# A change to a kernel

A Trainium2 kernel in raw Bass. Each change is traced through the code before it is run; then its result is given, and at the end why.

## The inputs

From the reference program:

~~~python
kernel_name = 'mk_conv_attn_hybrid_d2_conv_nchw256_r4_57004c'
~~~

The reference program's inputs, by name, type and shape:

~~~text
x: float32 [8, 64, 56, 56]
L0_conv_weight: float32 [64, 576]
L1_attn_Wq: float32 [64, 64]
L1_attn_bq: float32 [64]
L1_attn_Wk: float32 [64, 64]
L1_attn_bk: float32 [64]
L1_attn_Wv: float32 [64, 64]
L1_attn_bv: float32 [64]
L1_ffn_gate_w: float32 [64, 16]
L1_ffn_gate_b: float32 [16]
L1_ffn_w1: float32 [16, 64, 128]
L1_ffn_w2: float32 [16, 64, 128]
L1_ffn_w3: float32 [16, 128, 64]
~~~

## The kernel

This version passes the check below. Parts that the changes do not touch are left out, as marked.

~~~python
import concourse.bass as bass
from concourse import mybir
from contextlib import ExitStack
f32 = mybir.dt.float32
f32r = mybir.dt.float32r
i32 = mybir.dt.int32
u32 = mybir.dt.uint32
ALU = mybir.AluOpType
ACT = mybir.ActivationFunctionType
AX = mybir.AxisListType
BATCHES, CHANNELS, SIDE = 8, 64, 56
TOKENS = SIDE * SIDE
ROWS = 8
CHUNK = ROWS * SIDE
CHUNKS = TOKENS // CHUNK
ALL = BATCHES * CHUNKS
TILE = 112
PER = CHUNK // TILE
TILES = TOKENS // TILE
# ... lines 20 to 22 left out
EXPERTS, HIDDEN, TOP = 16, 128, 2
SLOTS = 128
SORTED_MOST = TOP * TOKENS // SLOTS + EXPERTS - 1
SLICE = -(-SORTED_MOST // CHUNKS)
PAIRS = SLICE // 2
SORTED_TILES = SLICE * CHUNKS
DIGIT = EXPERTS.bit_length() - 1
LAST_PAIRS = -(-(SORTED_MOST - SLICE * (CHUNKS - 1)) // 2)
ALL_PAIRS = PAIRS * (CHUNKS - 1) + LAST_PAIRS
FX_PARTS = ((0, 3), (3, PAIRS))
# ... lines 33 to 53 stand in the diff
GROUP = 4
Z_AFTER = 2
PROBS = 6
SHIFT = 26
# ... lines 58 to 63 stand in the diff
    def __call__(self, instruction, apart=False):
        instruction.then_inc(self.sem, 1)
        self.count += 1
        (wait_apart if apart else type(self.engine).wait_ge)(self.engine, self.sem, ONE + self.start + self.count)
class At:
    def __init__(self, u, c):
        self.u, self.c, self.static = u, c, isinstance(c, int)
        self.n = CHUNKS * u + c
        self.attends = 0 <= u < BATCHES
        self.ahead = self.attends and not (u == BATCHES - 1 and self.static and c == CHUNKS - 1)
# ... lines 74 to 113 stand in the diff
    sorted_x = [scratch(f"sorted_x{p}", (2 * ALL_PAIRS * SLOTS, 2 * CHANNELS)) for p in range(2)]
    sorted_y = [scratch(f"sorted_y{p}", (2 * ALL_PAIRS * SLOTS, CHANNELS)) for p in range(2)]
    kept = scratch("kept", (ALL, TILE, PER * CHANNELS))
    x_v = x.rearrange("b c h w -> b c (h w)")
    out_v = out.rearrange("b c h w -> b c (h w)")
    ctx = ExitStack()
    with ctx:
        def sb(name, shape, dt=f32):
            return ctx.enter_context(nc.sbuf_tensor(name, shape, dt))
# ... lines 123 to 126 left out
        before = sb("before", [TILE, TILE])
# ... lines 128 to 143 left out
        w12 = [sb(f"w12_{part}", [128, EXPERTS, 2 * HIDDEN], f32r) for part in ("hi", "lo")]
        w3s = sb("w3s", [HIDDEN, EXPERTS, CHANNELS])
# ... lines 146 to 151 left out
            sb(f"gn_{n}", [128, 1]) for n in ("mean", "d", "q", "e", "var", "rstd", "bias")]
# ... lines 153 to 174 left out
        xn2 = sb("xn2", [TILE, TILES, 2, CHANNELS], f32r)
# ... lines 176 to 182 left out
        gates = sb("gates", [TILE, 4, 2, TILES])
# ... lines 184 to 198 left out
        slot = sb("slot", [TILE, 4, TOP, TILES], u32)
        fx = sb("fx", [SLOTS, SLICE, 2, CHANNELS])
        fxT = sb("fxT", [128, 2 * SLOTS], f32r)
        th = sb("th", [SLOTS, 2, HIDDEN])
# ... lines 203 to 215 stand in the diff
        ps_m = [pb(f"ps_m{i}", [128, 512]) for i in range(2)]
        ps_o = pb("ps_o", [128, 512])
        ps_x = pb("ps_x", [128, 512])
# ... lines 219 to 221 left out
        names = """weights_in w12_in w_twice wt_done wt_ready aug_link aug_ready qk_prod_done qk_hi_ready qk_ready consts pool_chain
            w12_link w12_ready image_in w3_in x_st_in stats_done gn_link gn_mean_ready gn_mean_done gn_dev_ready gn_var_done
            gn_var_ready gn_rstd_ready gn_scale_ready xh_in xg_ready border_ready
            conv_done xconv_ready tt_done tok_ready ln_link ln_var ln_rstd xn_link xn_ready xt_done
            q_done q_ready k_ready
            qa_ready max_done max_red maxneg_ready shiftT_done shift_ready s_done p_ready pv_done
# ... lines 228 to 235 stand in the diff
        def cols(c):
            return bass.ds(c * CHUNK, CHUNK)
        def tiles(c):
            return bass.ds(c * PER, PER)
# ... lines 240 to 246 left out
        def _(sp):
            sp.wait_ge(started, 1)
# ... lines 249 to 260 left out
            for half in range(2):
                sp.dma_start(gate_s[64 * half:64 * half + 64, :], gate_w).then_inc(s["weights_in"], 16)
            def load_halo(b, c, count):
                wait_apart(sp, s["xconv_ready"], ONE + count)
                for half in range(2):
                    rows = halo(At(b - 1, c), half)
                    first = c * ROWS - 1 + half + rows.start
# ... lines 268 to 270 left out
                for half in range(2):
                    sp.dma_start(x_now[64 * half:64 * half + 64, :],
                                 x_v[b, :, bass.ds(c * CHUNK + half * (CHUNK // 2), CHUNK // 2)]).then_inc(s["xh_in"], 16)
            def load_slice(at, part):
                nxt = At(at.next_u, at.next_c) if at.static else None
                active, b, c, count = (at.active("experts"), at.batch("experts"), at.chunk("experts") + 1, PAIRS) \
                    if nxt is None else \
                    (nxt.active("experts"), nxt.batch("experts"), nxt.chunk("experts"), nxt.pair_count())
# ... lines 279 to 295 stand in the diff
                    wait_apart(sp, s["stats_done"], ONE + n)
# ... lines 297 to 307 stand in the diff
                    load_halo(0, 0, 0)
                if at.u == -1:
                    for pair in [at.c, at.c + 1] if at.static and at.c == CHUNKS - 1 else [at.c]:
                        wait_apart(sp, s["w12_ready"], ONE + pair)
                        for half in range(2):
                            for m, w in enumerate((w1, w2)):
                                sp.dma_start((th, up)[m][64 * half:64 * half + 64],
                                             w[bass.ds(pair * 2, 2)].rearrange("e c h -> c e h")).then_inc(s["w12_in"], 16)
                if at.active("post"):
                    r = at.index("post")
                    wait_apart(sp, s["o_used"], ONE + r + 1)
                    sp.dma_start(kept[bass.ds(r, 1)].rearrange("a p c -> (a p) c"),
                                 t_now[:].rearrange("p a c -> p (a c)")).then_inc(s["t_out_dma"], 16)
                if at.active("pre") and following is not None:
# ... lines 322 to 356 stand in the diff
            chain = Link(pool, s["pool_chain"], 0)
            chain(g.memset(ident[:], 0.0))
# ... lines 359 to 384 left out
            chain(g.memset(wk_a[:, 0, 0:1], 0.0))
            chain(g.memset(w_out[:], 0.0))
# ... lines 387 to 427 stand in the diff
            def norm2(at):
# ... lines 429 to 437 stand in the diff
            iterations(pool, body)
        @block.scalar
        def _(act):
            a = nc.scalar
            act.wait_ge(started, 1)
            def normed(at):
                n = at.index("pre")
                act.wait_ge(s["gn_scale_ready"], ONE + at.batch("pre") + 1)
# ... lines 446 to 455 left out
                a.activation(tok_held[:], tok[:, tiles(at.c), :], ACT.Copy).then_inc(s["held"], 1)
            def tokens(at):
                n = at.index("pre")
                if at.attends:
                    act.wait_ge(s["held"], ONE + at.n + 1)
# ... lines 461 to 464 left out
            def turned(at):
                n = at.index("pre")
                act.wait_ge(s["xt_done"], ONE + n + 1)
                a.activation(k_a[at.batch("pre") % 2][:, cols(at.c)], ps_y[:, 0:CHUNK], ACT.Copy).then_inc(s["k_ready"], 1)
            def turned2(at):
# ... lines 470 to 473 left out
            def gate_exp(at):
                r = at.index("post")
# ... lines 476 to 483 stand in the diff
            def expert(at, name, pair):
                f = at.pairs_before() + pair
                if name == "fx":
                    act.wait_ge(s["fx_t_done"], ONE + f + 1)
                    act.wait_ge(s["h_done"], ONE + f)
                    a.activation(fxT[:], ps_z[:, 0:2 * SLOTS], ACT.Copy).then_inc(s["fxT_ready"], 1)
# ... lines 490 to 496 stand in the diff
                    act.wait_ge(s["y_done"], ONE + f)
                    a.activation(hidT[:], (ps_z if at.attends else ps_m[0])[:, 0:2 * SLOTS], ACT.Copy).then_inc(s["ht_ready"], 1)
# ... lines 499 to 510 stand in the diff
                    .then_inc(s["qa_ready"], 1)
            def next_shift(n):
                wait_apart(act, s["shiftT_done"], ONE + n + 1)
# ... lines 514 to 519 stand in the diff
                        a.activation(prob[(at.n * TILES + i) % PROBS][:], ps_s[i % 2][0:TILE, 0:CHUNK], ACT.Exp).then_inc(s["p_ready"], 1)
                    if i == Z_AFTER and at.active("post"):
                        act.wait_ge(s["pv_done"], ONE + at.index("post") * TILES + TILES)
                        act.wait_ge(s["outp_done"], ONE + at.index("post"))
                        a.activation(z_s[:], ps_o[:, 0:CHUNK], ACT.Copy).then_inc(s["z_ready"], 1)
# ... lines 525 to 533 stand in the diff
                        next_shift(at.n + 1)
                if at.u == -1 and at.static and at.c == CHUNKS - 1:
                    next_queries(0)
                    next_shift(0)
            iterations(act, body)
        @block.vector
        def _(dve):
# ... lines 541 to 582 left out
            def stats(at):
# ... lines 584 to 624 left out
            def norm1(at):
                n = at.index("pre")
                dve.wait_ge(s["tok_ready"], ONE + n + 1)
                layer_norm(Link(dve, s["ln_link"], n * 5), tok[:, tiles(at.c), :], "ln_var", ln_c, ln_s)
# ... lines 629 to 639 left out
            def next_queries(n):
                dve.wait_ge(s["qa_ready"], ONE + n + 1)
                here = bass.ds(n % 2, 1)
# ... lines 643 to 654 left out
            def attended(at):
# ... lines 656 to 658 left out
                dve.wait_ge(s["held"], ONE + r + 1)
# ... lines 660 to 668 left out
            def norm2(at):
                r = at.index("post")
                dve.wait_ge(s["o_used"], ONE + r + 1)
# ... lines 672 to 679 stand in the diff
                link(v.tensor_tensor(ln2_c[:], ln2_c[:], ln2_s[:, 3, :].unsqueeze(2).to_broadcast([TILE, PER, CHANNELS]),
                                     ALU.mult))
                link(v.tensor_copy(hi, ln2_c[:]))
                v.tensor_tensor(lo, ln2_c[:], hi.bitcast(f32), ALU.subtract).then_inc(s["r_xn_ready"], 1)
            def gate(at):
                r, b, here = at.index("post"), at.batch("post"), tiles(at.chunk("post"))
                dve.wait_ge(s["logit_done"], ONE + r + 1)
                link = Link(dve, s["r_link"], r * 4)
                v.tensor_tensor(logit[:], ps_y[0:TILE, 0:PER * EXPERTS].rearrange("p (t e) -> p t e", e=EXPERTS),
                                gate_bb[:].unsqueeze(1).to_broadcast([TILE, PER, EXPERTS]), ALU.add)\
                    .then_inc(s["logit_used"], 1)
                wait_apart(dve, s["logit_used"], ONE + r + 1)
# ... lines 692 to 704 left out
            def gates_of(at):
                r, b, here = at.index("post"), at.batch("post"), tiles(at.chunk("post"))
# ... lines 707 to 725 left out
                v.tensor_tensor(flat3(upto), flat3(upto), ps_y[0:TILE, 0:EXPERTS * TILES], ALU.add).then_inc(s["rank_ready"], 1)
# ... lines 727 to 759 left out
            route_links = {}
            def expert(at, name, pair):
# ... lines 762 to 794 stand in the diff
                        reduces(at.n + 1, range(done, reach))
                        done = reach
# ... lines 797 to 805 stand in the diff
                        route_pick(b)
                    if routes and i in ROUTE:
                        ROUTE[i](b, link)
                    if i == NEXT_QUERIES and at.ahead:
                        next_queries(at.n + 1)
                    if i == MAX_TO and at.ahead:
                        max_total(at.n + 1)
                assert not routes or link.count == 25, link.count
                if at.u == -1 and at.static and at.c == CHUNKS - 1:
                    next_queries(0)
                    reduces(0, range(TILES))
                    max_total(0)
                    expert_weights(CHUNKS)
            iterations(dve, body)
        @block.tensor
        def _(pe):
# ... lines 822 to 869 left out
            def weigh(n, u, first):
                if first == 0:
                    pe.wait_ge(s["z_ready"], ONE + n)
                for i in range(first, first + GROUP):
                    pe.wait_ge(s["p_ready"], ONE + n * TILES + (i + 1))
# ... lines 875 to 877 left out
            class Bank:
                def __init__(self):
                    self.readers = []
                def take(self, *readers):
                    for name, count in self.readers:
# ... lines 883 to 888 stand in the diff
                pe.wait_ge(s["xg_ready"], ONE + n + 1)
                pe.wait_ge(s["border_ready"], ONE + edges(n))
# ... lines 891 to 898 left out
            def tokens(at):
                n = at.index("pre")
                bank_y.take(("tok_ready", n + 1))
                wait_apart(pe, s["xconv_ready"], ONE + n + 1)
# ... lines 903 to 905 left out
            def turned(at):
# ... lines 907 to 919 left out
            def attended(at):
# ... lines 921 to 927 left out
            def turned2(at):
# ... lines 929 to 934 left out
            def gate(at):
                r = at.index("post")
                bank_y.take(("logit_used", r + 1))
                for j in range(PER):
# ... lines 939 to 946 stand in the diff
                    last = t.transpose(ps_y[:, j * TILE:(j + 1) * TILE], t_out[:, j, :], ident[0:TILE, 0:TILE])
                last.then_inc(s["c_t_done"], 1)
            def mean(at):
# ... lines 950 to 967 left out
            picked = {}
            def expert(at, name, pair):
                f = at.pairs_before() + pair
                if name == "fx":
                    if pair == FX_PARTS[0][0]:
                        pe.wait_ge(s["fx_a_in"], ONE + (at.index("experts") + 1) * 16)
                    if pair == FX_PARTS[1][0]:
                        pe.wait_ge(s["fx_b_in"], ONE + (at.batch("experts") * (CHUNKS - 1) + at.chunk("experts") + 1) * 16)
                    if pair == 0:
                        pe.wait_ge(s["w3_in"], ONE + 16)
                        pe.wait_ge(s["experts_ready"], ONE + at.batch("experts") + 1)
# ... lines 979 to 982 left out
                    last.then_inc(s["fx_t_done"], 1)
                    for part, (first, last) in enumerate(FX_PARTS):
                        if pair == first:
                            code = pe.value_load(
# ... lines 987 to 1000 stand in the diff
                    (bank_z if at.attends else bank_turn).take(("ht_ready", f + 1))
                    pe.wait_ge(s["hid_ready"], ONE + f + 1)
# ... lines 1003 to 1005 left out
                    last.then_inc(s["ht_done"], 1)
                elif name == "down":
                    (bank_x if at.attends else bank_down).take(("fy_ready", f + 1))
# ... lines 1009 to 1032 stand in the diff
                    reach = max_reach(i)
                    if at.ahead:
                        maxima(at.n + 1, at.next_u, range(done, min(done + 1, reach)))
                    first = i - 1 - GROUP
                    if i % GROUP == 1 and first >= 0 and at.attends:
                        weigh(at.n, at.u, first)
                    if i == 1 and at.active("post"):
                        weigh(at.index("post"), at.batch("post"), TILES - GROUP)
                    if at.ahead:
                        maxima(at.n + 1, at.next_u, range(min(done + 1, reach), reach))
                        done = reach
                    if i == NEXT_QUERIES and at.ahead:
                        queries(at.n + 1, at.next_u, at.next_c)
# ... lines 1046 to 1054 stand in the diff
                    if routes and i == 15:
                        route_total(at.batch("post"))
                    if routes and i == 16:
                        route_rank(at.batch("post"))
                if at.u == -1 and at.static and at.c == CHUNKS - 1:
                    queries(0, 0, 0)
                    maxima(0, 0, range(TILES))
                    bank_y.take()
                    shift(0)
# ... lines 1064 to 1068 left out
def kernel(**inputs):
# ... lines 1070 to 1074 left out
    for name in INPUTS:
        a = np.ascontiguousarray(inputs[name])
        arrays[f"in_{name}"] = a
        args.append(nc.dram_tensor(f"in_{name}", a.shape, mybir.dt.from_np(a.dtype), kind="ExternalInput").ap())
    args.append(nc.dram_tensor("out_x", (BATCHES, CHANNELS, SIDE, SIDE), f32, kind="ExternalOutput").ap())
    build(nc, *args)
    return run_bass_kernel_spmd(nc, [arrays], core_ids=[0]).results[0]["out_x"]
~~~

## The check

Each version is built for the chip and then run in the instruction-level simulator with its race detector on. The run must end, and the outputs must be finite and agree with the reference within bounds. A version can fail by a data race, a semaphore race, a deadlock, NaN or inf, wrong values, a read of memory that it has not written, or a refusal by the build. The simulator fills memory that was never written with NaN and refuses most reads of bytes that still belong to an earlier tile.

## Change 1, to the kernel above

~~~diff
--- before.py
+++ after.py
@@ -33,21 +33,23 @@
 OCOLS = CHANNELS + 1
 GN_EPS, LN_EPS = 1e-5, 1e-5
 ONE = 1
-ZEROS = 2 * 16 * CHUNKS
+ROWS_MOVED = 16 * TOP * PER
 assert SLICE % 2 == 0 and TOKENS % CHUNK == 0 and 0 < LAST_PAIRS <= FX_PARTS[0][1]
-LAG = {"pre": -CHUNKS, "post": 1, "scatter": 1 + CHUNKS, "experts": 1 + 2 * CHUNKS, "combine": 1 + 3 * CHUNKS}
+LAG = {"pre": -CHUNKS, "post": 1, "experts": CHUNKS + 4}
+SCATTERS = ((0,), (1, 2, 3), (4, 5, 6), (), (), (), ())
+COMBINES = {5: (0, 1), 6: (2, 3), 7: (4, 5), 8: (6,)}
+COMBINE_AT, COMBINED_AT = (11, 19, 22), (12, 21, 23)
+LATE = ALL + 5
+LAST = LATE + 2 * CHUNKS - 1
 STEPS = [(2, "pre", "normed"),
          (4, "post", "attended"), (4, "post", "residual"), (4, "post", "norm2"), (4, "pre", "conv"), (4, "pre", "convolved"),
          (6, "held", "hold"), (7, "pre", "tokens"), (7, "post", "apply2"), (8, "post", "turned2"), (8, "pre", "norm1"),
          (10, "post", "gate"), (11, "post", "picked"), (12, "post", "gate_exp"), (12, "pre", "apply1"),
-         (13, "post", "gates"), (14, "pre", "turned"), (19, "combine", "combine"), (21, "combine", "combined"), (21, "stats", "stats"),
+         (13, "post", "gates"), (14, "pre", "turned"), (21, "stats", "stats"),
          (22, "stats", "mean"), (23, "stats", "deviation"), (24, "stats", "variance"), (25, "stats", "scale")]
 EXPERT_STEPS = sorted(
     (at + 5 * g, order, name, g) for g in range(PAIRS) for at, order, name in
     ((1, 1, "fx"), (3, 3, "hidden"), (3, 4, "gated"), (5, 0, "turn"), (7, 2, "down")))
-EXPERT_STEPS_ALONE = sorted(
-    (at + 4 * g, order, name, g) for g in range(PAIRS) for at, order, name in
-    ((0, 0, "fx"), (3, 0, "hidden"), (3, 1, "gated"), (5, 0, "turn"), (8, 1, "down")))
 NEXT_QUERIES = 0
 KEYS = slice(1, CHANNELS)
 MAX_FROM, MAX_TO = 2, 25
@@ -58,6 +60,8 @@
 def wait_apart(engine, sem, value):
     engine.wait_ge(sem, value)
     engine.nop(nofuse=True)
+def moved(count, parity):
+    return (count + 1 - parity) // 2 * ROWS_MOVED
 class Link:
     def __init__(self, engine, sem, start):
         self.engine, self.sem, self.start, self.count = engine, sem, start, 0
@@ -74,40 +78,56 @@
         self.next_u = u + 1 if self.static and c == CHUNKS - 1 else u
         self.next_c = 0 if self.static and c == CHUNKS - 1 else c + 1
     def index(self, stage):
-        first = CHUNKS * self.u - LAG[stage] + (self.c if self.static else 1)
-        last = first if self.static else first + CHUNKS - 3
-        if last < 0:
-            return 0
-        if first >= ALL:
-            return ALL
-        return CHUNKS * self.u - LAG[stage] + self.c
+        return min(max(self.n - LAG[stage], 0), ALL)
     def active(self, stage):
         if stage == "held":
             return self.attends
         if stage == "stats":
             return 0 <= self.u + 2 < BATCHES
-        first = CHUNKS * self.u - LAG[stage] + (self.c if self.static else 1)
-        return 0 <= first < ALL
+        return 0 <= self.n - LAG[stage] < ALL
+    def scatters(self):
+        return [CHUNKS * (self.u - 1) + c for c in SCATTERS[self.c]] if 0 <= self.u - 1 < BATCHES else []
+    def combines(self):
+        if self.n >= LATE:
+            return [(2, ALL - 2 * CHUNKS + self.n - LATE)]
+        image, place = (self.u - 3, self.c + CHUNKS) if self.c < 2 else (self.u - 2, self.c)
+        chunks = COMBINES[place] if place in COMBINES and 0 <= image < BATCHES - 2 else ()
+        return [(slot + 2 - len(chunks), CHUNKS * image + c) for slot, c in enumerate(chunks)]
+    def stores(self):
+        if self.attends:
+            return [self] if self.active("experts") else []
+        ends = self.n == ALL + LAG["experts"] - 1
+        return [At(*divmod(n, CHUNKS)) for n in range(self.n - 1, self.n + ends) if ALL <= n < ALL + LAG["experts"]]
+    def combined_before(self):
+        return sum(len(At(*divmod(n, CHUNKS)).combines()) for n in range(self.n))
     def batch(self, stage):
-        return (CHUNKS * self.u - LAG[stage] + (self.c if self.static else 1)) // CHUNKS
+        return (self.n - LAG[stage]) // CHUNKS
     def pair_count(self):
         return LAST_PAIRS if self.static and self.chunk("experts") == CHUNKS - 1 else PAIRS
     def pairs_before(self):
         index = self.index("experts")
-        if isinstance(index, int):
-            return index // CHUNKS * ALL_PAIRS + index % CHUNKS * PAIRS
-        return self.batch("experts") * ALL_PAIRS + self.chunk("experts") * PAIRS
+        return index // CHUNKS * ALL_PAIRS + index % CHUNKS * PAIRS
     def chunk(self, stage):
         return self.index(stage) - CHUNKS * self.batch(stage)
+def alone_pairs():
+    bodies = [At(*divmod(n, CHUNKS)) for n in range(ALL, ALL + LAG["experts"])]
+    return [(at, pair) for at in bodies for pair in range(at.pair_count())]
+def expert_steps(at):
+    if at.attends:
+        return [(i, name, at, pair) for i, _, name, pair in EXPERT_STEPS
+                if at.active("experts") and pair < at.pair_count()]
+    steps, pairs = [], alone_pairs()
+    here = [k for k, (mine, _) in enumerate(pairs) if mine.n == at.n]
+    if here and here[-1] == len(pairs) - 1:
+        here += [len(pairs) + k for k in range(3)]
+    for place, k in enumerate(here):
+        for name, behind in (("fx", 0), ("hidden", 1), ("gated", 1), ("down", 3), ("turn", 2)):
+            if 0 <= k - behind < len(pairs):
+                steps.append((1 + 4 * place, name) + pairs[k - behind])
+    return steps
 def iterations(engine, body):
-    for u in range(-2, BATCHES + 4):
-        if u == -2:
-            body(At(u, CHUNKS - 1))
-        elif u < BATCHES + 3:
-            for c in range(CHUNKS):
-                body(At(u, c))
-        else:
-            body(At(u, 0))
+    for n in range(-CHUNKS - 1, LAST + 1):
+        body(At(*divmod(n, CHUNKS)))
 def build(nc, x, conv_w, wq, bq, wk, bk, wv, bv, gate_w, gate_b, w1, w2, w3, out):
     def scratch(name, shape):
         return nc.dram_tensor(name, shape, f32, kind="Internal").ap()
@@ -203,13 +223,12 @@
         up = sb("up", [SLOTS, 2, HIDDEN])
         hid = sb("hid", [SLOTS, 2, HIDDEN])
         hidT = sb("hidT", [HIDDEN, 2 * SLOTS])
-        fy = sb("fy", [SLOTS, SLICE, CHANNELS])
+        fy = [sb(f"fy{p}", [SLOTS, SLICE, CHANNELS]) for p in range(2)]
         spare = (w3s[:].rearrange("p e c -> p (e c)"),
                  fx[:].rearrange("p t a c -> p (t a c)"))
         first_image = [at[:, half * CHUNK:(half + 1) * CHUNK] for at in spare for half in range(2)] + [z_s[:], xn2T[:], x_st[:]]
-        got1 = sb("got1", [TILE, PER, CHANNELS])
-        got2 = sb("got2", [TILE, PER, CHANNELS])
-        tc = sb("tc", [TILE, PER, CHANNELS])
+        got = [[sb(f"got{p}_{m}", [TILE, PER, CHANNELS]) for m in range(TOP)] for p in range(2)]
+        tc = [sb(f"tc{p}", [TILE, PER, CHANNELS]) for p in range(2)]
         t_out = sb("t_out", [TILE, PER, 128])
         out_s = sb("out_s", [CHANNELS, CHUNK])
         ps_s = [pb(f"ps_s{i}", [128, 512]) for i in range(2)]
@@ -228,8 +247,8 @@
             z_ready outp_done o_link o_used t_out_dma
             ln2_link r_var r_rstd xn2_link r_xn_ready r_t_done r_t_ready logit_done r_link gates_link logit_used gate_d_ready gate_e_ready
             gate_ready picks_ready total_done total_ready rank_done rank_ready rt_link slots_ready experts_ready
-            held scattered fx_a_in fx_b_in fx_t_done fxT_ready h_done th_ready f_link hid_ready ht_done
-            ht_ready y_done fy_ready fy_out gathered tc_in c_link c_ready c_t_done out_ready
+            held zeroed scattered0 scattered1 fx_a_in fx_b_in fx_t_done fxT_ready h_done th_ready f_link hid_ready ht_done
+            ht_ready y_done fy_ready fy_out0 fy_out1 gathered0 gathered1 tc_in0 tc_in1 c_link c_ready c_t_done out_ready
             stored""".split()
         s = {n: ctx.enter_context(nc.semaphore(n)) for n in names}
         block = ctx.enter_context(nc.Block())
@@ -279,17 +298,17 @@
                 first, last = FX_PARTS[part]
                 if active and first < count:
                     if part == 0:
-                        wait_apart(sp, s["scattered"], ZEROS + (b + 1) * (16 * TOP * TILES))
+                        for parity in range(2):
+                            wait_apart(sp, s[f"scattered{parity}"], moved((b + 1) * CHUNKS, parity))
                     if at.active("experts"):
                         wait_apart(sp, s["fx_t_done"], ONE + at.pairs_before() + min(last, at.pair_count()))
                     last = min(last, count)
                     sp.dma_start(fx[:, 2 * first:2 * last, :, :].rearrange("p t a c -> p t (a c)"),
                                  sorted_x[b % 2][bass.ds((c * SLICE + 2 * first) * SLOTS, 2 * (last - first) * SLOTS)]
                                  .rearrange("(t p) c -> p t c", p=SLOTS)).then_inc((s["fx_a_in"], s["fx_b_in"])[part], 16)
-            def store_out(at):
-                k = at.index("combine")
+            def store_out(k):
                 wait_apart(sp, s["out_ready"], ONE + k + 1)
-                sp.dma_start(out_v[at.batch("combine"), :, cols(at.chunk("combine"))], out_s[:]).then_inc(s["stored"], 16)
+                sp.dma_start(out_v[k // CHUNKS, :, cols(k % CHUNKS)], out_s[:]).then_inc(s["stored"], 16)
             def body(at, following=None):
                 if at.active("stats") and at.u > -2:
                     n = at.n + 2 * CHUNKS
@@ -297,11 +316,11 @@
                     for half in range(2):
                         sp.dma_start(x_st[64 * half:64 * half + 64, :], x_v[at.u + 2, :, cols(at.c)])\
                             .then_inc(s["x_st_in"], 16)
-                if at.active("combine"):
-                    k = at.index("combine")
-                    wait_apart(sp, s["c_ready"], ONE + k)
-                    sp.dma_start(tc[:].rearrange("p a c -> p (a c)"),
-                                 kept[bass.ds(k, 1)].rearrange("a p c -> (a p) c")).then_inc(s["tc_in"], 16)
+                for _, k in at.combines():
+                    if k >= 1:
+                        wait_apart(sp, s["c_ready"], ONE + k - 1)
+                    sp.dma_start(tc[k % 2][:].rearrange("p a c -> p (a c)"),
+                                 kept[bass.ds(k, 1)].rearrange("a p c -> (a p) c")).then_inc(s[f"tc_in{k % 2}"], 16)
                 if at.u == -2:
                     sp.wait_ge(s["stats_done"], ONE + CHUNKS)
                     sp.dma_start(w3s[:], w3.rearrange("e h c -> h e c")).then_inc(s["w3_in"], 16)
@@ -322,35 +341,26 @@
                     b, c = following
                     load_halo(b, c, at.index("pre") + 1)
                 load_slice(at, 0)
-                if at.active("combine") and at.attends:
-                    store_out(at)
                 load_slice(at, 1)
-                if at.active("combine") and not at.attends:
-                    store_out(at)
-                if at.active("experts"):
-                    many = 2 * at.pair_count()
-                    wait_apart(sp, s["fy_ready"], ONE + at.pairs_before() + at.pair_count())
-                    if at.batch("experts") >= 2:
-                        wait_apart(sp, s["gathered"], ZEROS + (at.batch("experts") - 1) * (16 * TOP * TILES))
-                    sp.dma_start(sorted_y[at.batch("experts") % 2][bass.ds(at.chunk("experts") * (SLICE * SLOTS), many * SLOTS)]
-                                 .rearrange("(t p) c -> p t c", p=SLOTS), fy[:, 0:many, :]).then_inc(s["fy_out"], 16)
-            body(At(-2, CHUNKS - 1))
-            for u in range(-1, BATCHES + 4):
-                if u == BATCHES + 3:
-                    body(At(u, 0))
-                    break
-                body(At(u, 0), (u + 1, 1))
-                for c in range(1, CHUNKS - 2):
-                    body(At(u, c), (u + 1, c + 1))
-                five = At(u, CHUNKS - 2)
-                body(five, (u + 1, CHUNKS - 1))
-                body(At(u, CHUNKS - 1), (u + 2, 0) if u + 2 < BATCHES else None)
+                for _, k in at.combines():
+                    store_out(k)
+                for mine in at.stores():
+                    e, b, many = mine.index("experts"), mine.batch("experts"), 2 * mine.pair_count()
+                    wait_apart(sp, s["fy_ready"], ONE + mine.pairs_before() + mine.pair_count())
+                    if b >= 2:
+                        for parity in range(2):
+                            wait_apart(sp, s[f"gathered{parity}"], moved((b - 1) * CHUNKS, parity))
+                    sp.dma_start(sorted_y[b % 2][bass.ds(mine.chunk("experts") * (SLICE * SLOTS), many * SLOTS)]
+                                 .rearrange("(t p) c -> p t c", p=SLOTS), fy[e % 2][:, 0:many, :]).then_inc(s[f"fy_out{e % 2}"], 16)
+            for n in range(-CHUNKS - 1, LAST + 1):
+                at, nxt = [At(*divmod(m, CHUNKS)) for m in (n, n + 1)]
+                body(at, (nxt.u + 1, nxt.c) if n >= -CHUNKS and nxt.u + 1 < BATCHES else None)
             sp.wait_ge(s["stored"], ONE + 16 * ALL)
         @block.gpsimd
         def _(pool):
             g = nc.gpsimd
             for n in names:
-                if n not in ("scattered", "gathered"):
+                if n not in ("zeroed", "scattered0", "scattered1", "gathered0", "gathered1"):
                     g.sem_inc(s[n], 1)
             g.sem_inc(started, 1)
             pool.wait_ge(started, 1)
@@ -387,41 +397,43 @@
             for half in range(2):
                 chain(g.memset(w_out[64 * half:64 * half + 1, CHANNELS:OCOLS], 1.0))
             chain(g.memset(t_out[:, :, CHANNELS:128], 0.0))
-            chain(g.memset(fy[:], 0.0))
+            chain(g.memset(fy[0][:], 0.0))
             g.memset(gn_q[:], 0.0).then_inc(s["consts"], 1)
             for p in range(2):
                 for c in range(CHUNKS):
                     many = min(SLICE, 2 * ALL_PAIRS - c * SLICE)
                     for half in range(2):
                         g.dma_start(sorted_x[p][c * SLICE * SLOTS:(c * SLICE + many) * SLOTS, half * CHANNELS:(half + 1) * CHANNELS]
-                                    .rearrange("(t p) c -> p t c", p=SLOTS), fy[:, 0:many, :])\
-                            .then_inc((s["scattered"], s["gathered"])[p], 16)
-            pool.wait_ge(s["scattered"], ZEROS + 0)
-            pool.wait_ge(s["gathered"], ZEROS + 0)
-            def scatter(at):
-                m, b = at.index("scatter"), at.batch("scatter")
+                                    .rearrange("(t p) c -> p t c", p=SLOTS), fy[0][:, 0:many, :])\
+                            .then_inc(s["zeroed"], 16)
+            pool.wait_ge(s["zeroed"], 4 * 16 * CHUNKS)
+            def scatter(m):
+                b, c = divmod(m, CHUNKS)
                 wait_apart(pool, s["slots_ready"], ONE + b + 1)
-                wait_apart(pool, s["scattered"], ZEROS + m * (16 * TOP * PER))
+                if m >= 2:
+                    wait_apart(pool, s[f"scattered{m % 2}"], m // 2 * ROWS_MOVED)
                 wait_apart(pool, s["r_xn_ready"], ONE + m + 1)
                 if b >= 2:
                     wait_apart(pool, s["fx_a_in"], ONE + (b - 1) * CHUNKS * 16)
                     wait_apart(pool, s["fx_b_in"], ONE + (b - 1) * (CHUNKS - 1) * 16)
-                for j in range(at.chunk("scatter") * PER, (at.chunk("scatter") + 1) * PER):
+                for j in range(c * PER, (c + 1) * PER):
                     for k in range(TOP):
                         g.indirect_dma_start(
                             out=sorted_x[b % 2], out_offset=bass.IndirectOffsetOnAxis(ap=slot[:, b % 4, k, j:j + 1], axis=0),
-                            in_=xn2[:, j, :, :].bitcast(f32).rearrange("p a c -> p (a c)"), in_offset=None).then_inc(s["scattered"], 16)
-            def gather(at):
-                k, b = at.index("combine"), at.batch("combine")
-                wait_apart(pool, s["fy_out"], ONE + (b + 1) * CHUNKS * 16)
-                wait_apart(pool, s["c_ready"], ONE + k)
+                            in_=xn2[:, j, :, :].bitcast(f32).rearrange("p a c -> p (a c)"), in_offset=None).then_inc(s[f"scattered{m % 2}"], 16)
+            def gather(k):
+                b, c = divmod(k, CHUNKS)
+                for parity in range(2):
+                    wait_apart(pool, s[f"fy_out{parity}"], ONE + ((b + 1) * CHUNKS + 1 - parity) // 2 * 16)
+                if k >= 1:
+                    wait_apart(pool, s["c_ready"], ONE + k - 1)
                 wait_apart(pool, s["slots_ready"], ONE + b + 1)
                 for j in range(PER):
-                    tile = at.chunk("combine") * PER + j
-                    for m, got in enumerate((got1, got2)):
+                    tile = c * PER + j
+                    for m in range(TOP):
                         g.indirect_dma_start(
-                            out=got[:, j, :], out_offset=None, in_=sorted_y[b % 2],
-                            in_offset=bass.IndirectOffsetOnAxis(ap=slot[:, b % 4, m, tile:tile + 1], axis=0)).then_inc(s["gathered"], 16)
+                            out=got[k % 2][m][:, j, :], out_offset=None, in_=sorted_y[b % 2],
+                            in_offset=bass.IndirectOffsetOnAxis(ap=slot[:, b % 4, m, tile:tile + 1], axis=0)).then_inc(s[f"gathered{k % 2}"], 16)
             def norm1(at):
                 wait_apart(pool, s["ln_var"], ONE + at.index("pre") + 1)
                 g.tensor_tensor(ln_s[:, 3, :], ln_s[:, 2, :], minus_half[0:TILE, :], ALU.pow).then_inc(s["ln_rstd"], 1)
@@ -429,9 +441,18 @@
                 wait_apart(pool, s["r_var"], ONE + at.index("post") + 1)
                 g.tensor_tensor(ln2_s[:, 3, :], ln2_s[:, 2, :], minus_half[0:TILE, :], ALU.pow).then_inc(s["r_rstd"], 1)
             def body(at):
-                for stage, name in (("scatter", scatter), ("post", norm2), ("pre", norm1), ("combine", gather)):
-                    if at.active(stage):
-                        name(at)
+                early = at.scatters() if at.c else []
+                early = early[:1] if at.attends else early
+                for m in early:
+                    scatter(m)
+                if at.active("post"):
+                    norm2(at)
+                if at.active("pre"):
+                    norm1(at)
+                for _, k in at.combines():
+                    gather(k)
+                for m in at.scatters()[len(early):]:
+                    scatter(m)
                 if at.active("stats") and at.static and at.c == CHUNKS - 1:
                     wait_apart(pool, s["gn_var_ready"], ONE + at.u + 3)
                     g.tensor_tensor(gn_rstd[:], gn_var[:], minus_half[:, 0:1], ALU.pow).then_inc(s["gn_rstd_ready"], 1)
@@ -476,8 +497,7 @@
                 act.wait_ge(s["gate_d_ready"], ONE + r + 1)
                 act.wait_ge(s["gate_ready"], ONE + r)
                 a.activation(gate_e[:], gate_d[:], ACT.Exp).then_inc(s["gate_e_ready"], 1)
-            def combined(at):
-                k = at.index("combine")
+            def combined(k):
                 act.wait_ge(s["c_t_done"], ONE + k + 1)
                 act.wait_ge(s["stored"], ONE + k * 16)
                 a.activation(out_s[:], ps_y[0:CHANNELS, 0:CHUNK], ACT.Copy).then_inc(s["out_ready"], 1)
@@ -490,7 +510,7 @@
                 elif name == "hidden":
                     act.wait_ge(s["h_done"], ONE + f + 1)
                     act.wait_ge(s["hid_ready"], ONE + f)
-                    a.activation(th[:], ps_x[:].rearrange("p (t m h) -> p t m h", t=2, m=2)[:, :, 0, :],
+                    a.activation(th[:], (ps_x if at.attends else ps_s[f % 2])[:].rearrange("p (t m h) -> p t m h", t=2, m=2)[:, :, 0, :],
                                  ACT.Tanh, scale=0.5).then_inc(s["th_ready"], 1)
                 elif name == "turn":
                     act.wait_ge(s["ht_done"], ONE + f + 1)
@@ -499,12 +519,12 @@
                 elif name == "down":
                     act.wait_ge(s["y_done"], ONE + f + 1)
                     if pair == 0:
-                        act.wait_ge(s["fy_out"], ONE + at.index("experts") * 16)
-                    a.activation(fy[:, 2 * pair:2 * pair + 2, :],
+                        act.wait_ge(s[f"fy_out{at.index('experts') % 2}"], ONE + at.index("experts") // 2 * 16)
+                    a.activation(fy[at.index("experts") % 2][:, 2 * pair:2 * pair + 2, :],
                                  (ps_x if at.attends else ps_m[1])[:, 0:2 * CHANNELS].rearrange("p (t c) -> p t c", c=CHANNELS),
                                  ACT.Copy, scale=0.5).then_inc(s["fy_ready"], 1)
             events = {"normed": normed, "hold": hold, "tokens": tokens, "turned": turned,
-                      "turned2": turned2, "gate_exp": gate_exp, "combined": combined}
+                      "turned2": turned2, "gate_exp": gate_exp}
             def next_queries(n):
                 act.wait_ge(s["q_done"], ONE + n + 1)
                 a.activation(q_a[:, bass.ds(n % 2, 1), :].rearrange("p a c -> p (a c)"), ps_y[:, 0:CHUNK], ACT.Copy)\
@@ -514,6 +534,7 @@
                 a.activation(q_a[0:1, bass.ds(n % 2, 1), :].rearrange("p a c -> p (a c)"), ps_y[0:1, 0:CHUNK], ACT.Copy)\
                     .then_inc(s["shift_ready"], 1)
             def body(at):
+                experts = expert_steps(at)
                 for i in range(TILES):
                     if at.attends:
                         act.wait_ge(s["s_done"], ONE + at.n * TILES + (i + 1))
@@ -525,9 +546,12 @@
                     for step, stage, name in STEPS:
                         if step == i and name in events and at.active(stage):
                             events[name](at)
-                    for step, _, name, pair in (EXPERT_STEPS if at.attends else EXPERT_STEPS_ALONE):
-                        if step == i and at.active("experts") and pair < at.pair_count():
-                            expert(at, name, pair)
+                    for place, k in at.combines():
+                        if i == COMBINED_AT[place]:
+                            combined(k)
+                    for step, name, mine, pair in experts:
+                        if step == i:
+                            expert(mine, name, pair)
                     if i == NEXT_QUERIES and at.ahead:
                         next_queries(at.n + 1)
                     if i == SHIFT and at.ahead:
@@ -672,8 +696,8 @@
                 layer_norm(Link(dve, s["ln2_link"], r * 5), t_now[:], "r_var", ln2_c, ln2_s)
             def apply2(at):
                 r = at.index("post")
-                if at.active("scatter"):
-                    dve.wait_ge(s["scattered"], ZEROS + (at.index("scatter") + 1) * (16 * TOP * PER))
+                if r >= CHUNKS:
+                    dve.wait_ge(s[f"scattered{(r - CHUNKS) % 2}"], ((r - CHUNKS) // 2 + 1) * ROWS_MOVED)
                 dve.wait_ge(s["r_rstd"], ONE + r + 1)
                 link = Link(dve, s["xn2_link"], r * 2)
                 hi, lo = [xn2[:, tiles(at.chunk("post")), part, :] for part in range(2)]
@@ -762,33 +786,35 @@
                 f = at.pairs_before() + pair
                 if name == "gated":
                     dve.wait_ge(s["th_ready"], ONE + f + 1)
-                    both = ps_x[:].rearrange("p (t m h) -> p t m h", t=2, m=2)
+                    both = (ps_x if at.attends else ps_s[f % 2])[:].rearrange("p (t m h) -> p t m h", t=2, m=2)
                     v.scalar_tensor_tensor(out=up[:], in0=th[:], scalar=1.0, in1=both[:, :, 0, :],
                                            op0=ALU.add, op1=ALU.mult).then_inc(s["f_link"], 1)
                     dve.wait_ge(s["f_link"], ONE + f + 1)
                     dve.wait_ge(s["ht_done"], ONE + f)
                     v.tensor_tensor(hid[:], up[:], both[:, :, 1, :], ALU.mult).then_inc(s["hid_ready"], 1)
-            def combine(at):
-                k, b = at.index("combine"), at.batch("combine")
-                dve.wait_ge(s["gathered"], ZEROS + (k + 1) * (16 * TOP * PER))
-                dve.wait_ge(s["tc_in"], ONE + (k + 1) * 16)
+            def combine(k):
+                b, c = divmod(k, CHUNKS)
+                dve.wait_ge(s[f"gathered{k % 2}"], (k // 2 + 1) * ROWS_MOVED)
+                dve.wait_ge(s[f"tc_in{k % 2}"], ONE + (k // 2 + 1) * 16)
                 link = Link(dve, s["c_link"], k * 2)
-                for m, got in enumerate((got1, got2)):
-                    last = v.tensor_tensor(got[:], got[:], gates[:, b % 4, m, tiles(at.chunk("combine"))].unsqueeze(2)
+                first, second = got[k % 2]
+                for m in range(TOP):
+                    last = v.tensor_tensor(got[k % 2][m][:], got[k % 2][m][:], gates[:, b % 4, m, tiles(c)].unsqueeze(2)
                                            .to_broadcast([TILE, PER, CHANNELS]), ALU.mult)
                 link(last)
-                link(v.tensor_tensor(got1[:], got1[:], got2[:], ALU.add))
+                link(v.tensor_tensor(first[:], first[:], second[:], ALU.add))
                 dve.wait_ge(s["c_t_done"], ONE + k)
-                v.tensor_tensor(t_out[:, :, 0:CHANNELS], tc[:], got1[:], ALU.add).then_inc(s["c_ready"], 1)
+                v.tensor_tensor(t_out[:, :, 0:CHANNELS], tc[k % 2][:], first[:], ALU.add).then_inc(s["c_ready"], 1)
             events = {"normed": border, "convolved": conv, "norm1": norm1,
                       "apply1": apply1, "residual": attended, "norm2": norm2, "apply2": apply2, "picked": gate,
-                      "gates": gates_of, "combine": combine,
+                      "gates": gates_of,
                       "stats": stats, "deviation": last_of_image(deviation), "scale": last_of_image(scale)}
             def body(at):
                 routes = at.static and at.c == 0 and at.active("post")
                 b = at.batch("post")
                 done = 0
                 link = Link(dve, s["rt_link"], b * 25)
+                experts = expert_steps(at)
                 for i in range(TILES):
                     if at.ahead:
                         reach = max_reach(i)
@@ -797,9 +823,12 @@
                     for step, stage, name in STEPS:
                         if step == i and name in events and at.active(stage):
                             events[name](at)
-                    for step, _, name, pair in (EXPERT_STEPS if at.attends else EXPERT_STEPS_ALONE):
-                        if step == i and at.active("experts") and pair < at.pair_count():
-                            expert(at, name, pair)
+                    for place, k in at.combines():
+                        if i == COMBINE_AT[place]:
+                            combine(k)
+                    for step, name, mine, pair in experts:
+                        if step == i:
+                            expert(mine, name, pair)
                     if i == 3 and at.u == -1:
                         expert_weights(at.c)
                     if routes and i == 14:
@@ -883,6 +912,7 @@
                         wait_apart(pe, s[name], ONE + count)
                     self.readers = list(readers)
             bank_x, bank_y, bank_z, bank_turn, bank_down = Bank(), Bank(), Bank(), Bank(), Bank()
+            bank_h = [Bank(), Bank()]
             def conv(at):
                 n = at.index("pre")
                 bank_z.take(("xconv_ready", n + 1))
@@ -939,8 +969,7 @@
                     last = t.matmul(ps_y[0:TILE, j * EXPERTS:(j + 1) * EXPERTS], xn2T[:, j * TILE:(j + 1) * TILE],
                                     gate_s[:], start=True, stop=True)
                 last.then_inc(s["logit_done"], 1)
-            def combined(at):
-                k = at.index("combine")
+            def combined(k):
                 bank_y.take(("out_ready", k + 1))
                 wait_apart(pe, s["c_ready"], ONE + k + 1)
                 for j in range(PER):
@@ -987,14 +1016,14 @@
                                 codes[0:1, at.batch("experts") % 4, bass.ds(at.chunk("experts"), 1), part:part + 1]
                                 .rearrange("p a b -> p (a b)"), min_val=0, max_val=EXPERTS ** (2 * (last - first)) - 1)
                             for j in range(2 * (last - first)):
-                                picked[2 * first + j] = (code >> (j * DIGIT)) & (EXPERTS - 1)
+                                picked[2 * (f - pair + first) + j] = (code >> (j * DIGIT)) & (EXPERTS - 1)
                 elif name == "hidden":
-                    bank_x.take(("hid_ready", f + 1))
+                    (bank_x if at.attends else bank_h[f % 2]).take(("hid_ready", f + 1))
                     pe.wait_ge(s["fxT_ready"], ONE + f + 1)
                     for j in range(2):
                         for part in range(2):
-                            last = t.matmul(ps_x[:, j * 2 * HIDDEN:(j + 1) * 2 * HIDDEN], fxT[:, j * SLOTS:(j + 1) * SLOTS],
-                                            w12[part][:, bass.ds(picked[2 * pair + j], 1), :].rearrange("p a b -> p (a b)"),
+                            last = t.matmul((ps_x if at.attends else ps_s[f % 2])[:, j * 2 * HIDDEN:(j + 1) * 2 * HIDDEN], fxT[:, j * SLOTS:(j + 1) * SLOTS],
+                                            w12[part][:, bass.ds(picked[2 * f + j], 1), :].rearrange("p a b -> p (a b)"),
                                             start=(part == 0), stop=(part == 1))
                     last.then_inc(s["h_done"], 1)
                 elif name == "turn":
@@ -1009,24 +1038,29 @@
                     pe.wait_ge(s["ht_ready"], ONE + f + 1)
                     for j in range(2):
                         last = t.matmul((ps_x if at.attends else ps_m[1])[:, j * CHANNELS:(j + 1) * CHANNELS], hidT[:, j * SLOTS:(j + 1) * SLOTS],
-                                        w3s[:, bass.ds(picked[2 * pair + j], 1), :].rearrange("p a b -> p (a b)"),
+                                        w3s[:, bass.ds(picked[2 * f + j], 1), :].rearrange("p a b -> p (a b)"),
                                         start=True, stop=True)
                     last.then_inc(s["y_done"], 1)
             events = {"conv": conv, "tokens": tokens, "turned": turned,
-                      "attended": attended, "turned2": turned2, "gate": gate, "combined": combined, "mean": mean,
+                      "attended": attended, "turned2": turned2, "gate": gate, "mean": mean,
                       "variance": variance}
             def body(at):
-                pre, post, k = (at.index(n) for n in ("pre", "post", "combine"))
-                bank_x.readers = [("fy_ready", at.pairs_before())]
-                bank_z.readers = [("ht_ready", at.pairs_before()), ("xconv_ready", pre)]
-                bank_turn.readers = [("ht_ready", at.pairs_before()), ("max_red", ALL * TILES)]
-                bank_down.readers = [("fy_ready", at.pairs_before()), ("max_red", ALL * TILES)]
-                bank_y.readers = [] if at.attends and not (at.static and at.c == 0) else \
-                    [("k_ready", pre), ("logit_used", post), ("out_ready", k),
-                     ("rank_ready", min(max(at.u - (at.static and at.c == 0), 0), BATCHES)),
+                pre, post = (at.index(n) for n in ("pre", "post"))
+                if at.n <= ALL:
+                    bank_x.readers = [("fy_ready", at.pairs_before())]
+                    bank_z.readers = [("ht_ready", at.pairs_before()), ("xconv_ready", pre)]
+                if at.n == ALL:
+                    for bank in bank_h:
+                        bank.readers = [("p_ready", ALL * TILES)]
+                    for bank in (bank_turn, bank_down):
+                        bank.readers = [("max_red", ALL * TILES)]
+                bank_y.readers = [] if at.attends and at.c else \
+                    [("k_ready", pre), ("logit_used", post), ("out_ready", at.combined_before()),
+                     ("rank_ready", min(max(at.u - (at.c == 0), 0), BATCHES)),
                      ("gn_var_ready", min(max(at.u + 2, 0), BATCHES))]
                 routes = at.static and at.c == 0 and at.active("post")
                 done = 0
+                experts = expert_steps(at)
                 for i in range(TILES):
                     if at.attends:
                         scores(at, i)
@@ -1046,9 +1080,12 @@
                     for step, stage, name in STEPS:
                         if step == i and name in events and at.active(stage):
                             events[name](at)
-                    for step, _, name, pair in (EXPERT_STEPS if at.attends else EXPERT_STEPS_ALONE):
-                        if step == i and at.active("experts") and pair < at.pair_count():
-                            expert(at, name, pair)
+                    for place, k in at.combines():
+                        if i == COMBINED_AT[place]:
+                            combined(k)
+                    for step, name, mine, pair in experts:
+                        if step == i:
+                            expert(mine, name, pair)
                     if i == SHIFT and at.ahead:
                         bank_y.take()
                         shift(at.n + 1)
~~~

### Trace

1. Hunks in order.
 - Constants: "experts" lag 11, `SCATTERS`, `COMBINES`, LATE = 56+5 = 61, LAST = 61+14-1 = 74, `ROWS_MOVED` = 128.
 - `moved`, and `At.index/scatters/combines/stores`, `alone_pairs`, `expert_steps`: new schedules; bodies run n = -8..74.
 - Buffers: `fy`, `got`, `tc` become pairs (about 5.6 KiB more per partition).
 - Semaphores: `zeroed`, and parity pairs for scattered, gathered, tc_in, fy_out.
 - SP: `load_slice` waits, tc loads, `store_out(k)`, the loop over `at.stores()`.
 - Pool: zeroing, `scatter(m)`, `gather(k)`, the body order.
 - ACT, DVE: `combined(k)`, `combine(k)`, `apply2`, hidden results from `ps_s[f % 2]` in the tail.
 - PE: `bank_h`, `picked` keyed by f, readers of the banks.

2. Shapes: SORTED_MOST = 49+15 = 64, SLICE 10, PAIRS 5, LAST_PAIRS 2, ALL_PAIRS 32. The rest of the SBUF list is left out, so no total can be formed.

3. Scatters. Image b routes in the body n = 7(b+1). That body issues chunk 0, the next issues 1, 2, 3 and the third 4, 5, 6. Is xn2 overwritten early? `apply2` for r waits `scattered{(r-7)%2}` for (r-7)//2+1 groups of 128. For r = 7 that is one group of even parity, m = 0, issued one body before. Group m waits `m // 2 * ROWS_MOVED`, so only one group per parity is in flight, and a partial count from m+2 cannot stand in for m. In the body c = 1, the early scatter needs slots ready in the previous body and does not block norm2. Closed by those waits.

4. First expert load of image b comes in body 7b+10. It waits `moved((b+1)*7, parity)`: for b = 0, 4 even and 3 odd groups, exactly m = 0..6. Reuse of `sorted_x[b % 2]` waits fx_a_in for (b-1)*7 loads and fx_b_in for (b-1)*6. Image b-2 finishes loading in body 7b+2, before the scatter at 7b+7. No cycle.

5. Combines. Image b has k = 0, 1 in body 7b+19, 2, 3 in 7b+20, 4, 5 in 7b+21 and 6 in 7b+22. Image 5 ends with k = 41 in body 57. Late bodies take k = 42+(n-61), ending with k = 55 at n = 74. `gather(k)` waits `c_ready >= ONE + k - 1`, which means combine(k-2) is done; it had waited on its own gather. `got[k % 2]`, `tc[k % 2]` and both parity counts are safe. For k = 1 the other half is used. Closed.

6. Tail experts. At the place of pair k, PE issues fx k, hidden k-1, down k-3, turn k-2. ACT's fx copy k waits h_done for k-1, which PE issues right after the fx transposes, and PE does not need that copy first. DVE's hid for k-1 waits ht_done of k-2, whose turn needs hid_ready from the place before. ACT's hidT copy of k-2 waits y_done of k-3, and down precedes turn on PE. `ps_s` starts behind `("p_ready", ALL * TILES)`, and later behind hid_ready through `bank_h`. Body 66 has 2 pairs plus 3 drain places, steps 1 to 17, inside 28. No cycle found.

7. `fy` reuse: ACT's `down` with pair 0 waits `fy_out{e%2} >= ONE + e // 2 * 16`, so the store of e-2 has landed. In the tail, SP body n-1 stores expert body n-2, which is e-2 for body n. Its preceding `store_out` depends only on combine of body n-1. Closed.

8. Does `stores()` name every tail body once? The code is `ends = self.n == ALL + LAG["experts"] - 1`, true at n = 66, and `for n in range(self.n - 1, self.n + ends) if ALL <= n < ALL + LAG["experts"]`.
 - n = 56: range(55, 56), filtered out.
 - n = 57: [56].
 - n = 65: [64].
 - n = 66: range(65, 67) gives [65, 66].
 - n = 67: `ends` is False, range(66, 67) gives [66], and 56 <= 66 < 67 holds.
 - n = 68: 67 is filtered out.
 Expert body 66 is therefore stored twice, in SP bodies 66 and 67. SP's loop runs to n = 74, so body 67 is reached.

9. What does the second store touch? For At(66), e = 55, b = 7, chunk 6, many = 4. Both DMAs write `sorted_y[1]` rows from 6*1280 = 7680 for 512 rows, and both increment `fy_out1` by 16. The sem stands at 1+27*16 = 433 before the first, 449 after it and 465 after the second. The waits before the second store are fy_ready (old), `gathered` for images up to 5 (old), and, earlier in SP's body, `c_ready` for combine(46) and `out_ready` for k = 48. None is on `fy_out1`. The Trainium skill's DMA page says two DMAs on one queue are not ordered in their writes; only the completion semaphore orders them.

10. Does another wait order it indirectly? k = 48 belongs to image 6, and `gather(48)` waits fy_out parity counts for 49 stores only: 25 even, 24 odd. Neither includes e = 55. So these `fy_out` counts do not show that the first store landed. The two writes of the same DRAM rows have no wait on `fy_out1` between them.

11. The readers: `gather(49)` in body 68 reads `sorted_y[1]` for image 7. It waits `fy_out1 >= ONE + 56 // 2 * 16` = 449, met by the first store, and `c_ready >= ONE + 48`, which is combine(47). The second store comes only after combine(48) and `store_out(48)`. Pool can issue gather 49 and then 50 while SP issues the duplicate. Nothing makes gather 49 or 50 wait for 465, and nothing makes the duplicate wait for these gathers. The rewritten rows hold identical values, as ACT writes `fy[1]` no more, so values would survive, but the duplicate and gathers 49 and 50 remain unordered.

12. Semaphore view: both stores increment `fy_out1`, on which the 449 wait stands, so a semaphore race may be another reading of the same defect. The conflicting DRAM accesses exist whatever that wait sees.

13. Remaining places. `slot` and `gates` rotate over 4 images: image b is combined until body 7b+22, while image b+4 begins its gates at 7b+29. `zeroed` is waited for 4*16*7 = 448 = 28 DMAs of 16, matching 2*7*2. `picked[2 * f + j]` agrees with `2 * (f - pair + first) + j`. These close.

14. Ranking: the duplicated store of expert body 66 is certain in the issued program, and image 7's gathers 49 and 50 on `sorted_y[1]` are not ordered with it. No earlier deadlock or value fault was found. Forecast: a data race in DRAM, with a semaphore race on `fy_out1` as the nearest alternative. Harmless equal bytes leave some chance of a pass if same-value overlap goes unreported.

Verdict before the run: it fails with a data race (chance of passing: 22 in 100).

### Result

The version passed the check.

## Why change 1 passed

A near version deadlocked:

~~~text
DeadlockException: Deadlock detected!
simulate(): machine quiescent with 5 timeline(s) still parked — deadlock:
  Core 0: PE waits for DVE, DVE waits for PL, PL waits for SP, SP waits for PE.
  Core 0: PE is stuck at I-53294 (EventSemaphore, just before kernel.py:973): c_ready (Sem202) is 43 and must be >= 44. DVE I-24038 (TensorTensor, kernel.py:804) would add 1, but comes 5 instructions after I-24031, where DVE is stuck; 13 more instructions would add to it.
[cut]
~~~

From that version to this one:

~~~diff
--- before.py
+++ after.py
@@ -38,7 +38,8 @@
 LAG = {"pre": -CHUNKS, "post": 1, "experts": CHUNKS + 4}
 SCATTERS = ((0,), (1, 2, 3), (4, 5, 6), (), (), (), ())
-COMBINES = {4: (0, 1), 5: (2, 3), 6: (4, 5), 7: (6,)}
-COMBINE_AT, COMBINED_AT = (11, 19), (12, 21)
-LAST = ALL + 2 * CHUNKS
+COMBINES = {5: (0, 1), 6: (2, 3), 7: (4, 5), 8: (6,)}
+COMBINE_AT, COMBINED_AT = (11, 19, 22), (12, 21, 23)
+LATE = ALL + 5
+LAST = LATE + 2 * CHUNKS - 1
 STEPS = [(2, "pre", "normed"),
          (4, "post", "attended"), (4, "post", "residual"), (4, "post", "norm2"), (4, "pre", "conv"), (4, "pre", "convolved"),
@@ -88,7 +89,9 @@
         return [CHUNKS * (self.u - 1) + c for c in SCATTERS[self.c]] if 0 <= self.u - 1 < BATCHES else []
     def combines(self):
-        image, place = (self.u - 3, 7) if self.c == 0 else (self.u - 2, self.c)
-        chunks = COMBINES[place] if place in COMBINES and 0 <= image < BATCHES else ()
-        return [(slot + len(COMBINE_AT) - len(chunks), CHUNKS * image + c) for slot, c in enumerate(chunks)]
+        if self.n >= LATE:
+            return [(2, ALL - 2 * CHUNKS + self.n - LATE)]
+        image, place = (self.u - 3, self.c + CHUNKS) if self.c < 2 else (self.u - 2, self.c)
+        chunks = COMBINES[place] if place in COMBINES and 0 <= image < BATCHES - 2 else ()
+        return [(slot + 2 - len(chunks), CHUNKS * image + c) for slot, c in enumerate(chunks)]
     def stores(self):
         if self.attends:
~~~

The easiest place to break is an image's first gather in the tail. `gather(k)` waits for all of its image's stores on `fy_out0` and `fy_out1`. For k = 42 that is 49 stores, the last being e = 48 from expert body 59. Past n = 56, `stores()` leaves that store to SP body 60, after `load_slice` and `store_out`.

The near version mapped place 4 to (0, 1), so k = 42 and 43 fell in body 60 itself. PE's `combined(42)` at step 12 waits `c_ready` >= ONE + 43 = 44, the value in the message. DVE waits for Pool's gather, and Pool waits for SP's store. SP waits for PE: likely `fx_t_done` in `load_slice(at, 1)`, whose pairs 3 and 4 come at steps 13 and 17, behind the stuck wait. Even without that wait, `store_out(42)` stands before the store.

Here `0 <= image < BATCHES - 2` and `if self.n >= LATE`, with LATE = 61, put k = 42 in body 61. Body 60 then has no combine, so its store can issue. Image 7's last store is first issued in body 66 and its duplicate in body 67, and k = 49 comes in body 68. The deciding rule comes from the code: in-order engine programs whose waits must not form a cycle.

The trace in hindsight. Step 8 read the code correctly: At(66) is stored in SP bodies 66 and 67, and the passing version has this duplicate. Step 14 went wrong by turning it into "Forecast: a data race in DRAM". It gave most of the weight to the checker reporting it, though it left some chance that equal bytes go unreported. The run reported neither that nor step 12's semaphore race; why is not printed. The bytes written are equal, as step 11 itself noted. The pass does not prove order on a chip, but equal bytes would not change the values.

Step 7 closed with "Its preceding `store_out` depends only on combine of body n-1". It never followed that combine to its gather's `fy_out` waits and back to SP's later stores, the cycle of the near version. Step 5 checked `c_ready` only. Comparing body 60's store of e = 48 with body 61's gather would have shown the margin. Step 1's growth is 2560 + 2048 + 1024 = 5632 bytes, 5.5 KiB, not 5.6. Step 13's "until body 7b+22" holds only for images 0 to 5: images 6 and 7 are combined until bodies 67 and 74, which is harmless because no later image reuses their places in `slot` and `gates`.

To carry over. When stores move to a later body of an in-order queue, check for each image's first gather that its last store is issued before any wait that depends on that gather. A duplicate store is a weak basis for forecasting a reported race until each wait before it has been followed back through its chain.
